# Expert-phase token numbers: loaded by DMA from the DRAM row buffer into a deeper `ids` ring, replacing the GpSimd copies

A Trainium2 kernel in raw Bass, reviewed for correctness before it was run.

## The reference

~~~python
import numpy as np
import jax
import jax.numpy as jnp
def _softmax(x, axis=-1):
    return jax.nn.softmax(x, axis=axis)
def _gelu(x):
    return jax.nn.gelu(x, approximate=True)
def _silu(x):
    return jax.nn.silu(x)
def _sigmoid(x):
    return jax.nn.sigmoid(x)
def _layernorm(x, axis=-1, eps=1e-05):
    m = jnp.mean(x, axis=axis, keepdims=True)
    v = jnp.var(x, axis=axis, keepdims=True)
    return (x - m) / jnp.sqrt(v + eps)
def _scatter_add(tgt, idx, src, axis=0):
    return tgt.at[idx].add(src)
def _segment_sum(src, seg, n):
    return jax.ops.segment_sum(src, seg, n)
kernel_name = 'mk_seq_postln_d1_jaxref_r4_702da6'
def setup_inputs(seed: int=0):
    np.random.seed(seed)
    _w = jnp.asarray
    def _L0_attn_setup():
        import jax, jax.numpy as jnp
        import numpy as np
        B, T, D = (4, 512, 256)
        def ste_sign(x):
            return jax.lax.stop_gradient(jnp.sign(x) - x) + x
        key = jax.random.key(seed)
        kx, kq, kk, kv = jax.random.split(key, 4)
        return {'x': jax.random.normal(kx, (B, T, D), dtype=jnp.float32), 'bv_q': jax.random.normal(kq, (D,), dtype=jnp.float32) * 0.02, 'bv_k': jax.random.normal(kk, (D,), dtype=jnp.float32) * 0.02, 'bv_v': jax.random.normal(kv, (D,), dtype=jnp.float32) * 0.02}
    _L0_attn_in = _L0_attn_setup()
    def _L0_ffn_setup():
        import math
        import jax, jax.numpy as jnp
        import numpy as np
        CAPACITY_FACTOR = 1.25
        key = jax.random.key(seed)
        ks = jax.random.split(key, 5)
        B, S, H, F, E = (4, 1024, 256, 256, 32)
        scale_in = 1.0 / math.sqrt(H)
        scale_mid = 1.0 / math.sqrt(F)
        return {'x': jax.random.normal(ks[0], (B, S, H), dtype=jnp.float32), 'w_router': jax.random.normal(ks[1], (H, E), dtype=jnp.float32) * scale_in, 'w_gate': jax.random.normal(ks[2], (E, H, F), dtype=jnp.float32) * scale_in, 'w_up': jax.random.normal(ks[3], (E, H, F), dtype=jnp.float32) * scale_in, 'w_down': jax.random.normal(ks[4], (E, F, H), dtype=jnp.float32) * scale_mid}
    _L0_ffn_in = _L0_ffn_setup()
    _d = {'L0_attn_x': _L0_attn_in['x'], 'L0_attn_bv_q': _L0_attn_in['bv_q'], 'L0_attn_bv_k': _L0_attn_in['bv_k'], 'L0_attn_bv_v': _L0_attn_in['bv_v'], 'L0_ffn_w_router': _L0_ffn_in['w_router'], 'L0_ffn_w_gate': _L0_ffn_in['w_gate'], 'L0_ffn_w_up': _L0_ffn_in['w_up'], 'L0_ffn_w_down': _L0_ffn_in['w_down']}
    _x0 = _d['L0_attn_x']
    _d['L0_attn_x'] = jax.random.normal(jax.random.fold_in(jax.random.key(seed), 1), (4, 2048, 256), dtype=_x0.dtype)
    del _x0
    return _d
def reference(L0_attn_x, L0_attn_bv_q, L0_attn_bv_k, L0_attn_bv_v, L0_ffn_w_router, L0_ffn_w_gate, L0_ffn_w_up, L0_ffn_w_down):
    def _L0_attn_ref(x, bv_q, bv_k, bv_v):
        import jax, jax.numpy as jnp
        import numpy as np
        B, T, D = (4, 512, 256)
        def ste_sign(x):
            return jax.lax.stop_gradient(jnp.sign(x) - x) + x
        d = x.shape[-1]
        scale = d ** (-0.5)
        bq = ste_sign(bv_q)
        bk = ste_sign(bv_k)
        bv = ste_sign(bv_v)
        Q = ste_sign(x * bq)
        K = ste_sign(x * bk)
        V = x * bv
        scores = jnp.einsum('btd,bsd->bts', Q, K) * scale
        t = x.shape[1]
        causal = jnp.tril(jnp.ones((t, t), dtype=bool))
        scores = jnp.where(causal, scores, -jnp.inf)
        attn = jax.nn.sigmoid(scores * 4.0)
        attn = jnp.where(causal, attn, 0.0)
        return jnp.einsum('bts,bsd->btd', attn, V)
    def _L0_ffn_ref(x, w_router, w_gate, w_up, w_down):
        import math
        import jax, jax.numpy as jnp
        import numpy as np
        CAPACITY_FACTOR = 1.25
        B, S, H = x.shape
        E = w_gate.shape[0]
        T = B * S
        C = int(math.ceil(CAPACITY_FACTOR * T / E))
        xt = x.reshape(T, H)
        logits = xt @ w_router
        probs = jax.nn.softmax(logits, axis=-1)
        top1 = jnp.argmax(probs, axis=-1)
        gate = jnp.take_along_axis(probs, top1[:, None], axis=1)[:, 0]
        onehot = jax.nn.one_hot(top1, E, dtype=jnp.int32)
        pos = jnp.cumsum(onehot, axis=0)[jnp.arange(T), top1] - 1
        accepted = pos < C
        slot = jnp.where(accepted, top1 * C + pos, E * C)
        buf = jnp.zeros((E * C + 1, H), dtype=x.dtype).at[slot].set(xt)
        buf = buf[:E * C].reshape(E, C, H)
        g = jnp.einsum('ech,ehf->ecf', buf, w_gate)
        u = jnp.einsum('ech,ehf->ecf', buf, w_up)
        y = jnp.einsum('ecf,efh->ech', jax.nn.silu(g) * u, w_down)
        out_tok = y.reshape(E * C, H)[jnp.clip(slot, 0, E * C - 1)]
        out_tok = jnp.where(accepted[:, None], out_tok * gate[:, None], 0.0)
        return (xt + out_tok).reshape(B, S, H)
    x = L0_attn_x
    x = _layernorm(x + _L0_attn_ref(x, L0_attn_bv_q, L0_attn_bv_k, L0_attn_bv_v), axis=-1)
    x = _layernorm(x + _L0_ffn_ref(x, L0_ffn_w_router, L0_ffn_w_gate, L0_ffn_w_up, L0_ffn_w_down), axis=-1)
    return x
_drawn_inputs = setup_inputs
def setup_inputs(seed=0):
    import zlib
    import numpy as np
    out = dict(_drawn_inputs(seed))
    spreads = {}
    factors = {}
    for name, (base, spread) in spreads.items():
        noise = np.random.default_rng([zlib.crc32(name.encode()), seed]).standard_normal(out[name].shape)
        drawn = base * np.exp(spread * noise) if base else spread * noise
        out[name] = jnp.asarray(drawn.astype(out[name].dtype))
    for name, factor in factors.items():
        out[name] = (out[name] * factor).astype(out[name].dtype)
    return out
~~~

## The kernel before

This version passed the check below.

Parts that the change does not touch are left out, as marked.

~~~python
from contextlib import ExitStack
import numpy as np
import concourse.bass as bass
from concourse import mybir
ALU = mybir.AluOpType
ACT = mybir.ActivationFunctionType
AX_X = mybir.AxisListType.X
F32 = mybir.dt.float32
F32R = mybir.dt.float32r
BF16 = mybir.dt.bfloat16
U32 = mybir.dt.uint32
P = 128
EPS = 1e-5
MASKED = -30000.0
SKIP = 65536.0
NOBODY = 1 << 20
GT = 4
GQ = GT * P
WRING = 5
SB = 4
PV = SB
SUM = {0: (4, 4), 1: (13, 13), 2: (23, 24), 3: (40, 40)}
STATS = {3: 1, 0: 6, 1: 17, 2: 25}
NORM = {3: (6, 6, 7, 7), 0: (10, 11, 11, 11), 1: (21, 22, 23, 23), 2: (30, 31, 31, 32)}
TURN = {3: 5, 0: 11, 1: 20, 2: 29}
COPY = {3: 9, 0: 14, 1: 23, 2: 33}
ROUTE = {3: 6, 0: 12, 1: 24, 2: 30}
LCOPY = {3: 9, 0: 16, 1: 28, 2: 34}
LTURN = {3: 6, 0: 13, 1: 26, 2: 31}
PICK = {3: 9, 0: 16, 1: 29, 2: 33}
COUNT = {3: 8, 0: 17, 1: 28, 2: 34}
EXPS = {3: 14, 0: 18, 1: 31, 2: 35}
PLACE = {3: 11, 0: 20, 1: 30, 2: 38}
GATE = {3: (14, 15), 0: (18, 19), 1: (30, 30), 2: (37, 39)}
AHEAD = (0, 1)
SIGN = {2: 0, 3: 17, 0: 25, 1: 37}
PREP = {2: 6, 3: 17, 0: 35, 1: 36}
QUERY = {2: 7, 3: 20, 0: 26, 1: 39}
KEY = {1: (1, 3), 2: (8, 10), 3: (24, 24), 0: (31, 33)}
VHIGH = {2: 13, 3: 26, 0: 34, 1: 39}
def kernel_body(nc, x, bv_q, bv_k, bv_v, w_router, w_gate, w_up, w_down, out):
    B, T, D = x.shape
    E, _, F = w_gate.shape
    NT = B * T // P
    NG = T // GQ
    DC, FC = D // P, F // P
    N_TOK = B * T
    CAP = -(-5 * N_TOK // (4 * E))
    ROW = D + 2
    CT = -(-CAP // P)
    CFULL = CAP // P
    CREST = CAP - CFULL * P
    SLOTS = E * CAP
    ZR = 2
    assert NG == 4 and DC == 2 and FC == 2 and NT == 64 and CREST > 0 and E == 32
    STEPS = [(g, j) for g in range(NG) for j in range(GT * g + GT)]
    OFF = [0, 4, 12, 24]
    NS = len(STEPS)
    END = [OFF[g] + GT * g + GT for g in range(NG)]
    U = 4
    assert (E - 4) % U == 0
    out_rows = out.rearrange("b t d -> (b t) d")
    buf = nc.dram_tensor("expert_rows", [SLOTS, ROW], F32)
    buf_rows = buf.ap()
    with ExitStack() as ctx:
        def sb(name, shape, dt):
            return ctx.enter_context(nc.sbuf_tensor(name, shape, dt))
        def sem(name):
            return ctx.enter_context(nc.semaphore(name))
        ps = ctx.enter_context(nc.psum_tensor("ps", [P, 8, 512], F32))
# ... lines 71 to 75 left out
        iota_d = sb("iota_d", [P, GT, E], F32)
        tok = sb("tok", [P, GT], U32)
        mhalf = sb("mhalf", [P, GT], F32)
        mone = sb("mone", [P, GT], F32)
# ... lines 80 to 90 left out
        a_buf = sb("a_buf", [P, FC * CAP], F32)
        hl_ring = sb("hl_ring", [P, 2, WRING, GQ], F32R)
        res_even = sb("res", [P, GT, D], F32)
        stats = sb("stats", [P, 2, GT, 6], F32)
        mv = sb("mv", [P, GT, 2], F32)
        small = sb("small", [P, 8, GT], F32)
        xrow = sb("xrow", [P, 2, GT, ROW], F32)
        alone = sb("alone", [P, 2, GT, D], F32)
        x1_t = sb("x1_t", [P, DC, GQ], F32)
        lg_t = sb("lg_t", [P, P], F32)
        top = sb("top", [P, GT], F32)
        topd = sb("topd", [P, GT], F32)
        hot = sb("hot", [P, 2, GT + 1, E], BF16)
        below = sb("below", [P, GT, E], F32)
        sg = sb("sg", [P, 2, GT, E], F32)
        quot = sb("quot", [P, GT, E], F32)
        pm = sb("pm", [P, GT, E], F32)
        rt = sb("rt", [P, 2, GT], F32)
        slot = sb("slot", [P, 2, GT], U32)
        raw = xall[:, 0:6 * U, :].rearrange("p (s k) f -> p s k f", k=6)
        WK = 5
        w_h, w_l = (v_hl[:, n, 0:WK * 3, :].rearrange("p (s k) f -> p s k f", s=3) for n in range(2))
        r_flat = hl_ring[:, :, :, :].rearrange("p a r t -> p (a r t)")
        XN = DC * 2 * CAP
        x_h, x_l = (r_flat[:, n * 2 * XN:(n + 1) * 2 * XN].rearrange("p (s k t) -> p s k t", s=2, t=2 * CAP)
                    for n in range(2))
        HN = FC * CAP
        act_s = a_buf[:, 0:HN].rearrange("p (k t) -> p k t", k=FC)
        act_h = sb("act_h", [P, 2, CAP + CREST], F32)
        act_r = sb("act_r", [P, 2, 2, CAP + CREST], F32R)
        xs = sb("xs", [P, U, CT, ROW], F32)
        zero = xs[:, 0, :, :].rearrange("p a w -> p (a w)")[:, 0:ZR * ROW]
        RO = CT * ROW
        res_odd = xs[:, :, :, :].rearrange("p s t w -> p (s t w)")[:, RO:RO + GT * D]\
            .rearrange("p (i d) -> p i d", d=D)
        res = (res_even, res_odd)
        z = sb("z", [P, 2, CT, D], F32)
        v_f32 = z[:, :, :, :].rearrange("p a t d -> p (a t) d")[:, 0:GT, :]
        zst = sb("zst", [P, CT, 6], F32)
        zmv = sb("zmv", [P, 2, CT, 2], F32)
        zrs = sb("zrs", [P, 2, 4, CT], F32)
        zq = sb("zq", [P, 5, CT], F32)
        ids = sb("ids", [P, U, CT], U32)
        o_s = alone[:, :, 0:CT, :]
        x_in = [sem(f"x_in{q}") for q in range(NG)]
        bvec_in = sem("bvec_in")
        bv_row_in = sem("bv_row_in")
        w_r_in = sem("w_r_in")
        zero_step = sem("zero_step")
        zero_out = sem("zero_out")
        consts = sem("consts")
        consts_step = sem("consts_step")
        table_ready = sem("table_ready")
        bsgn_ready = sem("bsgn_ready")
        bv_row_ready = sem("bv_row_ready")
        qksgn_ready = sem("qksgn_ready")
        sgn_ready = sem("sgn_ready")
        vs_ready = sem("vs_ready")
        vs_first = sem("vs_first")
        vh_first = sem("vh_first")
        v_first = sem("v_first")
        vh_ready = sem("vh_ready")
        v_ready = sem("v_ready")
        sgn_turned = sem("sgn_turned")
        qt_ready = sem("qt_ready")
        qt_in = sem("qt_in")
        kt_ready = sem("kt_ready")
        key_first = sem("key_first")
        scores_ready = sem("scores_ready")
        a_ready = sem("a_ready")
        ah_ready = sem("ah_ready")
        al_ready = sem("al_ready")
        pv_done = sem("pv_done")
        res_ready = sem("res_ready")
        stats_step = sem("stats_step")
        mv_ready = sem("mv_ready")
        rstd_step = sem("rstd_step")
        x1_ready = sem("x1_ready")
        x1_late = sem("x1_late")
        x1_turned = sem("x1_turned")
        x1t_ready = sem("x1t_ready")
        x1t_late = sem("x1t_late")
        lgt_done = sem("lgt_done")
        lgt_ready = sem("lgt_ready")
        logits_done = sem("logits_done")
        route_step = sem("route_step")
        hot_ready = sem("hot_ready")
        below_ready = sem("below_ready")
        sg_ready = sem("sg_ready")
        counts_done = sem("counts_done")
        pos_read = sem("pos_read")
        seen_ready = sem("seen_ready")
        gate_step = sem("gate_step")
        gate_ready = sem("gate_ready")
        slot_ready = sem("slot_ready")
        tok_step = sem("tok_step")
        alone_ready = sem("alone_ready")
        alone_out = [sem(f"alone_out{i}") for i in range(2)]
        scattered = [sem(f"scattered{i}") for i in range(2)]
        raw_in = [sem(f"raw_in{i}") for i in range(U)]
        xs_in = [sem(f"xs_in{i}") for i in range(U)]
        rest_in = [sem(f"rest_in{i}") for i in range(U)]
        xs_turned = sem("xs_turned")
        xh_ready = sem("xh_ready")
        xl_ready = sem("xl_ready")
        wh_ready = sem("wh_ready")
        wl_ready = sem("wl_ready")
        silu_ready = sem("silu_ready")
        pad_ready = sem("pad_ready")
        hp_ready = sem("hp_ready")
        hh_ready = sem("hh_ready")
        hl_ready = sem("hl_ready")
        h_ready = sem("h_ready")
        gu_done = sem("gu_done")
        y_done = sem("y_done")
        z_step = sem("z_step")
        zst_step = sem("zst_step")
        zmv_clear = sem("zmv_clear")
        zmv_ready = sem("zmv_ready")
        zr_step = sem("zr_step")
        zrs_ready = sem("zrs_ready")
        zq_step = sem("zq_step")
        root_ready = sem("root_ready")
        ids_half = sem("ids_half")
        ids_ready = sem("ids_ready")
        os_ready = sem("os_ready")
        os_out = [sem(f"os_out{i}") for i in range(2)]
        def atleast(eng, s, value, settle=False):
            if isinstance(value, int) and value <= 0:
                return
            if settle and not isinstance(value, int):
                value = eng.to_reg(value)
                eng.wait_ge(consts, 10)
            eng.wait_ge(s, value)
        block = ctx.enter_context(nc.Block())
        M0, M1 = 6, 7
        RN = 8
        logits = ps[:, M0, 0:GT * E].rearrange("p (i e) -> p i e", e=E)
        own_pos, over = (ps[:, M0, (GT + n) * E:(GT + n) * E + GT] for n in range(2))
        def x1_by_act(G, tiles):
            return G * GT + (min(tiles, GT // 2) if isinstance(G, int) and G == B * NG - 1 else tiles)
        def tiles_of(e):
            return range(CFULL + e % 2)
        def tiles_to(e):
            return (2 * CFULL + 1) * (e // 2) + CFULL * (e % 2)
        def turned_cols(e):
            return (e % 2) * CAP, (e % 2) * CAP + CAP
        def pair_tile_cols(e, t):
            if t == CFULL:
                return (0, P) if e % 2 else (CFULL * P, CFULL * P + P)
            lo = t * P + (e % 2) * P
            return lo, lo + P
        def own_cols(e):
            return (e % 2) * CREST, (e % 2) * CREST + CAP
        def cols(k):
            g, j = STEPS[k]
            return g, j, max(0, j - GT * g) * P
        @block.sync
        def _(sp):
            def load_x(b, q):
                src = x[b, q * GQ:(q + 1) * GQ, :].rearrange("(i p) d -> p i d", p=P)
                sp.dma_start(xall[:, bass.ds(b * (T // P) + GT * q, GT), :], src).then_inc(x_in[q], 16)
            load_x(0, 0)
            sp.dma_start(bv_row[:, :], bv_v.partition_broadcast(P)).then_inc(bv_row_in, 16)
            for n, v in enumerate((bv_q, bv_k)):
                sp.dma_start(bvec[:, n, :], v.rearrange("(c p) -> p c", p=P),
                             allow_slow_non_contiguous=True).then_inc(bvec_in, 16)
            load_x(0, 1)
            sp.dma_start(w_r[:, :, :], w_router.rearrange("(c p) e -> p c e", p=P)).then_inc(w_r_in, 16)
            for q in range(2, NG):
                load_x(0, q)
            sp.wait_ge(zero_step, 3)
            zrows = buf_rows.rearrange("(n p r) w -> n p (r w)", p=P, r=ZR)
            for n in range(SLOTS // (P * ZR)):
                sp.dma_start(zrows[n], zero).then_inc(zero_out, 16)
            def store_alone(G, par):
                atleast(sp, alone_ready, G + 1)
                dst = out_rows[bass.ds(G * GQ, GQ), :].rearrange("(i p) d -> p i d", p=P)
                sp.dma_start(dst, alone[:, par, :, :]).then_inc(alone_out[par], 16)
            def turn_signs(b, q):
                sp.wait_ge(sgn_ready, b * NG + q + 1)
                sp.wait_ge(scores_ready, (b - 1) * NS + min(NS, OFF[3] + GT * q + GT))
                sp.dma_start(q_t[:, q, :, :].rearrange("p c (i t) -> p (c i) t", t=P),
                             sgn[:, :, :, :].rearrange("p c i d -> p (c i d)"), transpose=True).then_inc(qt_in, 16)
            def next_x(b, q):
                sp.wait_ge(v_ready, (b - 1) * NG + q + 1)
                sp.wait_ge(sgn_ready, (b - 1) * NG + q + 1)
                load_x(b, q)
            for b in range(1, B):
                G = (b - 1) * NG
                if b > 1:
                    turn_signs(b - 1, 2)
                    store_alone(G - 1, (NG - 1) % 2)
                next_x(b, 0)
                store_alone(G, 0)
                next_x(b, 1)
                if b > 1:
                    turn_signs(b - 1, 3)
                next_x(b, 2)
                store_alone(G + 1, 1)
                turn_signs(b, 0)
                next_x(b, 3)
                store_alone(G + 2, 0)
                turn_signs(b, 1)
            turn_signs(B - 1, 2)
            store_alone((B - 1) * NG - 1, (NG - 1) % 2)
            turn_signs(B - 1, 3)
            def load_raw(e, s):
                for n, w in enumerate((w_gate, w_up, w_down)):
                    sp.dma_start(raw[:, s, 2 * n:2 * n + 2, :],
                                 w[e].rearrange("(c p) f -> p c f", p=P)).then_inc(raw_in[s], 16)
            def load_xs(e):
                rows = buf_rows[e * CAP:e * CAP + CFULL * P, :]
                sp.dma_start(xs[:, e % U, 0:CFULL, :], rows.rearrange("(i p) w -> p i w", p=P))\
                    .then_inc(xs_in[e % U], 16)
            def load_rest(m):
                for h in range(2):
                    e = 2 * m + h
                    sp.dma_start(xs[h * CREST:(h + 1) * CREST, m % U, CFULL, :],
                                 buf_rows[e * CAP + CFULL * P:(e + 1) * CAP, :]).then_inc(rest_in[m % U], 16)
            last = (B - 1) * NG
            for s in range(U):
                sp.wait_ge(res_ready, 6 * (s + 1))
                load_raw(s, s)
            for q in range(NG - 1):
                store_alone(last + q, q % 2)
            for par in range(2):
                sp.wait_ge(scattered[par], 16 * GT * B * NG // 2)
            load_xs(0)
            sp.dma_start(xs[CREST:2 * CREST, 0, CFULL, :], buf_rows[CAP + CFULL * P:2 * CAP, :]).then_inc(rest_in[0], 16)
            load_xs(1)
            store_alone(last + NG - 1, (NG - 1) % 2)
            load_xs(2)
            load_rest(1)
            load_xs(3)
            load_rest(2)
            load_rest(3)
            for e in range(E - U):
                sp.wait_ge(z_step, tiles_to(e + 1))
                sp.wait_ge(ids_ready, e + 1)
                load_xs(e + U)
                if e % 2 and e // 2 + U < E // 2:
                    load_rest(e // 2 + U)
                sp.wait_ge(wh_ready, e + 1)
                sp.wait_ge(wl_ready, e + 1)
                sp.wait_ge(y_done, (e + 1) * CT)
                load_raw(e + U, e % U)
            for par in range(2):
                sp.wait_ge(alone_out[par], 16 * B * NG // 2)
        @block.gpsimd
        def _(pool):
            g_ = nc.gpsimd
            g_.memset(zero, 0.0).then_inc(zero_step, 1)
            pool.wait_ge(zero_step, 1)
            g_.memset(zero.rearrange("p (r w) -> p r w", w=ROW)[:, :, D + 1].bitcast(U32), NOBODY)\
                .then_inc(zero_step, 2)
            g_.memset(ident[:, :], 0.0).then_inc(consts_step, 1)
            g_.memset(identb[:, :], 0.0).then_inc(consts_step, 1)
            g_.memset(tri[:, :], 1.0).then_inc(consts_step, 1)
            g_.memset(maskb[:, :], 0.0).then_inc(consts_step, 1)
            g_.memset(onesb[:, :], 1.0).then_inc(consts, 1)
            g_.memset(mhalf[:, :], -0.5).then_inc(consts, 1)
            g_.memset(mone[:, :], -1.0).then_inc(consts, 1)
            g_.memset(spare[:, :], 0.0).then_inc(consts, 1)
            pool.wait_ge(consts_step, 4)
            for m in (ident, identb):
                g_.affine_select(out=m[:, :], in_=m[:, :], compare_op=ALU.not_equal, fill=1.0, base=0,
                                 pattern=[[-1, P]], channel_multiplier=1).then_inc(consts, 1)
            g_.affine_select(out=tri[:, :], in_=tri[:, :], compare_op=ALU.is_ge, fill=0.0, base=0,
                             pattern=[[1, P]], channel_multiplier=-1).then_inc(consts, 1)
            g_.affine_select(out=maskb[:, :], in_=maskb[:, :], compare_op=ALU.is_ge, fill=MASKED, base=0,
                             pattern=[[1, P]], channel_multiplier=-1).then_inc(consts, 1)
            g_.iota(iota_d[:, :, :], pattern=[[0, GT], [-1, E]], base=E, channel_multiplier=0,
                    allow_small_or_imprecise_dtypes=True).then_inc(consts, 1)
            g_.iota(tok[:, :], pattern=[[P, GT]], base=0, channel_multiplier=1,
                    allow_small_or_imprecise_dtypes=True).then_inc(consts, 1)
            def values_signed(b, q):
                atleast(pool, x_in[q], (b + 1) * 16, settle=True)
                atleast(pool, v_ready, b * NG + q, settle=True)
                g_.tensor_tensor(v_f32, xall[:, bass.ds(b * (T // P) + GT * q, GT), :],
                                 bv_row[:, :].unsqueeze(1).broadcast_to([P, GT, D]), ALU.mult).then_inc(vs_ready, 1)
            def values_low(b, q):
                sl = slice(GT * q, GT * q + GT)
                atleast(pool, vh_ready, b * NG + q + 1, settle=True)
                g_.tensor_tensor(v_hl[:, 1, sl, :], v_f32, v_hl[:, 0, sl, :].bitcast(F32), ALU.subtract)\
                    .then_inc(v_ready, 1)
            def rstd(G, par):
                atleast(pool, mv_ready, (G + 1) * GT, settle=True)
                atleast(pool, alone_ready, G, settle=True)
                base = G * RN
# ... lines 381 to 402 left out
            def token_numbers(G, par):
                g_.tensor_copy(xrow[:, par, :, D + 1].bitcast(U32), tok[:, :]).then_inc(tok_step, 1)
                atleast(pool, tok_step, G * 2 + 1, settle=True)
                g_.tensor_scalar(tok[:, :], tok[:, :], float(GQ), None, ALU.add).then_inc(tok_step, 1)
                atleast(pool, tok_step, G * 2 + 2, settle=True)
            def scatter(G, par):
                atleast(pool, gate_ready, G + 1, settle=True)
                atleast(pool, slot_ready, G + 1, settle=True)
                for i in range(GT):
                    g_.indirect_dma_start(
                        out=buf_rows, out_offset=bass.IndirectOffsetOnAxis(ap=slot[:, par, i:i + 1], axis=0),
                        in_=xrow[:, par, i, :], in_offset=None, bounds_check=SLOTS - 1,
                        oob_is_err=False).then_inc(scattered[par], 16)
# ... lines 416 to 424 left out
                values_low(b, 2)
                rows_alone(n, 2 * b, 0)
                token_numbers(n, 0)
                if not first:
                    scatter(n - 1, 1)
                rstd(n + 1, 1)
                values_signed(b, 3)
                if first:
                    pool.wait_ge(zero_out, 16 * (SLOTS // (P * ZR)))
                rows_alone(n + 1, 2 * b, 1)
                token_numbers(n + 1, 1)
                scatter(n, 0)
                rstd(n + 2, 0)
                values_low(b, 3)
                if not last:
                    values_signed(b + 1, 0)
                rows_alone(n + 2, 2 * b + 1, 0)
                token_numbers(n + 2, 0)
                scatter(n + 1, 1)
                if not last:
                    values_low(b + 1, 0)
                    pool.wait_ge(gate_step, 3 * (n + 2) + 2)
                    values_signed(b + 1, 1)
                if not last:
                    scatter(n + 2, 0)
            pool.wait_ge(consts, 10)
            pool.wait_ge(bv_row_ready, 1)
            pool.wait_ge(x_in[0], 16)
            g_.tensor_tensor(v_f32[:, 0:1, :], xall[:, 0:1, :], bv_row[:, :].unsqueeze(1), ALU.mult)\
                .then_inc(vs_first, 1)
            pool.wait_ge(key_first, 1)
            g_.tensor_tensor(v_f32[:, 1:GT, :], xall[:, 1:GT, :],
                             bv_row[:, :].unsqueeze(1).broadcast_to([P, GT - 1, D]), ALU.mult).then_inc(vs_ready, 1)
            pool.wait_ge(v_first, 1)
            pool.wait_ge(v_ready, 1)
            values_signed(0, 1)
            values_low(0, 1)
            batch(0, True, False)
            for b in range(1, B - 1):
                batch(b, False, False)
            batch(B - 1, False, True)
            last = (B - 1) * NG
            def numbers(R, n):
                e, p = R * U + n, n % 2
                pool.wait_ge(xs_in[e % U], 16 * (e // U + 1))
                atleast(pool, os_out[p], 16 * (CFULL + p) * (e // 2 - 1))
                g_.tensor_copy(ids[:, e % U, 0:CFULL], xs[:, e % U, 0:CFULL, D + 1].bitcast(U32)).then_inc(ids_half, 1)
                if p == 1:
                    m = e // 2
                    pool.wait_ge(rest_in[m % U], 32 * (m // U + 1))
                    g_.tensor_copy(ids[:, e % U, CFULL:CT], xs[:, m % U, CFULL:CT, D + 1].bitcast(U32))\
                        .then_inc(ids_half, 1)
                pool.wait_ge(ids_half, 3 * (e // 2) + 1 + 2 * p)
                pool.sem_inc(ids_ready, 1)
            def second_rstd(R, n):
                e, p = R * U + n, n % 2
                ct = CFULL + p
                pool.wait_ge(zmv_ready, tiles_to(e + 1))
                g_.tensor_scalar(zrs[:, p, 0, 0:ct], zmv[:, p, 0:ct, 1], EPS / 4, None, ALU.add).then_inc(zr_step, 1)
                g_.tensor_tensor(zrs[:, p, 3, 0:ct], zmv[:, p, 0:ct, 0], mone[:, 0:ct], ALU.mult).then_inc(zr_step, 1)
                pool.wait_ge(zr_step, 3 * e + 2)
                g_.tensor_tensor(zrs[:, p, 1, 0:ct], zrs[:, p, 0, 0:ct], mhalf[:, 0:ct], ALU.pow)\
                    .then_inc(zr_step, 1)
                pool.wait_ge(zr_step, 3 * e + 3)
                g_.tensor_tensor(zrs[:, p, 2, 0:ct], zrs[:, p, 3, 0:ct], zrs[:, p, 1, 0:ct], ALU.mult)\
                    .then_inc(zrs_ready, 1)
            def store(R, n, tiles):
                e, p = R * U + n, n % 2
                pool.wait_ge(ids_ready, e + 1)
                for t in tiles:
                    pool.wait_ge(os_ready, tiles_to(e) + t + 1)
                    g_.indirect_dma_start(
                        out=out_rows, out_offset=bass.IndirectOffsetOnAxis(ap=ids[:, e % U, t:t + 1], axis=0),
                        in_=o_s[:, p, t, :], in_offset=None, bounds_check=N_TOK - 1,
                        oob_is_err=False).then_inc(os_out[p], 16)
            rstd(last + 3, 1)
            scatter(last + 2, 0)
            pool.wait_ge(x1_ready, x1_by_act(last + 3, GT))
            pool.wait_ge(x1_late, GT // 2)
            token_numbers(last + 3, 1)
            scatter(last + 3, 1)
            rows_alone(last + 3, 2 * B - 1, 1)
            def turn(R, n):
                if n >= 3:
                    store(R, n - 3, range(1))
                if n >= 2:
                    second_rstd(R, n - 2)
                numbers(R, n)
                if n >= 3:
                    store(R, n - 3, tiles_of(n - 3)[1:])
            turn(0, 0)
            turn(0, 1)
            turn(0, 2)
            for par in range(2):
                pool.wait_ge(alone_out[par], 16 * B * NG // 2)
            for R in range((E - 4) // U):
                for n in range(3, 3 + U):
                    turn(R, n)
            RL = (E - 4) // U
            turn(RL, 3)
            store(RL, 1, range(1))
            second_rstd(RL, 2)
            store(RL, 1, tiles_of(1)[1:])
            store(RL, 2, tiles_of(2))
            store(RL, 3, tiles_of(3))
            for par in range(2):
                pool.wait_ge(os_out[par], 16 * (CFULL + par) * E // 2)
        @block.scalar
        def _(act):
            s_ = nc.scalar
            act.wait_ge(consts, 10)
            s_.activation(spare[:, :], spare[:, :], ACT.Sigmoid).then_inc(table_ready, 1)
            def signs(b, q):
                act.wait_ge(x_in[q], (b + 1) * 16)
                if b > 0:
                    atleast(act, qt_in, 16 * ((b - 1) * NG + q))
                atleast(act, sgn_turned, min(b * NG + q, NG))
                s_.activation(sgn[:, :, :, :].rearrange("p c i d -> p i c d"),
                              xall[:, bass.ds(b * (T // P) + GT * q, GT), :].rearrange("p i (c d) -> p i c d", d=P),
                              ACT.Sign)\
                    .then_inc(sgn_ready, 1)
            def values_high(b, q):
                act.wait_ge(vs_ready, b * NG + q + 1)
                atleast(act, pv_done, (b - 1) * NS + OFF[3] + GT * q + GT)
                s_.activation(v_hl[:, 0, GT * q:GT * q + GT, :], v_f32, ACT.Copy).then_inc(vh_ready, 1)
            def weights(b, k):
                g, j, lo = cols(k)
                n = b * NS + k
                act.wait_ge(scores_ready, n + 1)
                atleast(act, pv_done, n - WRING + 1)
# ... lines 555 to 578 left out
            def high_weights(R, n):
                e, s, p = R * U + n, n % U, n % 2
                act.wait_ge(raw_in[s], 48 * (R + n // U + 1))
                atleast(act, y_done, CT * (e - 2))
                atleast(act, wl_ready, e - 2)
                s_.activation(w_h[:, e % 3, :, :], raw[:, s, 0:WK, :], ACT.Copy).then_inc(wh_ready, 1)
# ... lines 585 to 636 left out
            for par in range(2):
                act.wait_ge(scattered[par], 16 * GT * B * NG // 2)
            act.dma_start(xs[0:CREST, 0, CFULL, :], buf_rows[CFULL * P:CAP, :]).then_inc(rest_in[0], 16)
            def high_x(R, n):
                e, p = R * U + n, n % 2
# ... lines 642 to 645 left out
                if p == 0:
                    s_.activation(x_h[:, e // 2 % 2, :, 0:CFULL * P + P], ps[:, 0:DC, 0:CFULL * P + P], ACT.Copy)\
                        .then_inc(xh_ready, 1)
                else:
                    s_.activation(x_h[:, e // 2 % 2, :, hi - CFULL * P:hi], ps[:, 0:DC, 0:CFULL * P], ACT.Copy)\
                        .then_inc(xh_ready, 1)
            def silu(R, n, f):
# ... lines 653 to 656 left out
            def high_hidden(R, n):
                e, p = R * U + n, n % 2
                lo, hi = own_cols(e)
                act.wait_ge(hp_ready, e + 1)
                atleast(act, y_done, (e - 1) * CT)
                s_.activation(act_r[:, p, 0, lo:hi], ps[:, 3, 0:CAP], ACT.Copy).then_inc(hh_ready, 1)
            def second_norm(R, n):
                e, p = R * U + n, n % 2
                act.wait_ge(zrs_ready, e + 1)
                atleast(act, os_out[p], 16 * (CFULL + p) * (e // 2))
                for t in tiles_of(e):
                    s_.activation(o_s[:, p, t, :], z[:, p, t, :], ACT.Identity,
# ... lines 669 to 687 left out
            RL = (E - 4) // U
# ... lines 689 to 697 left out
        def _(pe):
# ... lines 699 to 774 left out
            def counts(G):
                pe.wait_ge(hot_ready, G + 1)
                pe.wait_ge(seen_ready, G + 1)
                rows = hot[:, G % 2, :, :]
                mm(logits, tri[:, :], rows[:, 0:GT, :], start=True, stop=False, skip_group_check=True)
                for h in range(GT - 1):
                    mm(logits[:, h + 1:GT, :], onesb[:, :],
                       rows[:, h, :].unsqueeze(1).broadcast_to([P, GT - 1 - h, E]), start=False, stop=False,
                       skip_group_check=True)
                mm(logits, onesb[:, :], rows[:, GT, :].unsqueeze(1).broadcast_to([P, GT, E]), start=False, stop=True,
                   skip_group_check=True).then_inc(counts_done, 1)
            def batch(b, first, last):
                for k in range(NS):
# ... lines 788 to 800 left out
                    for g in (3, 0, 1, 2):
                        if g == 3 and first:
                            continue
                        G = (b - 1 if g == 3 else b) * NG + g
# ... lines 805 to 830 left out
            G = B * NG - 1
# ... lines 832 to 848 left out
            def turn_x(R, n):
                e = R * U + n
                m = e // 2
                pe.wait_ge(xs_in[e % U], 16 * (e // U + 1))
                atleast(pe, xh_ready, e)
                atleast(pe, xl_ready, e)
                for c in range(DC):
                    for t in range(CFULL):
                        last = nc.tensor.transpose(ps[:, c, t * P:(t + 1) * P], xs[:, e % U, t, c * P:(c + 1) * P],
                                                   ident[:, :])
                if e % 2 == 0:
                    pe.wait_ge(rest_in[m % U], 32 * (m // U + 1))
                    for c in range(DC):
                        last = nc.tensor.transpose(ps[:, c, CFULL * P:CT * P], xs[:, m % U, CFULL, c * P:(c + 1) * P],
                                                   ident[:, :])
                last.then_inc(xs_turned, 1)
# ... lines 865 to 887 left out
            def down(R, n):
# ... lines 889 to 893 left out
                wh, wl = w_h[:, e % 3, 4, :], w_l[:, e % 3, 4, :]
                for t in range(CT):
                    bank, side = 6 + t // 2, slice((t % 2) * D, (t % 2 + 1) * D)
                    lo, hi = pair_tile_cols(e, t)
                    o = ps[:, bank, side]
                    mm(o, act_r[:, p, 0, lo:hi], wh, start=(t < CFULL or p == 0), stop=False, skip_group_check=True)
                    mm(o, act_r[:, p, 0, lo:hi], wl, start=False, stop=False, skip_group_check=True)
                    mm(o, act_r[:, p, 1, lo:hi], wh, start=False, stop=False, skip_group_check=True)
# ... lines 902 to 921 left out
            RL = (E - 4) // U
# ... lines 923 to 926 left out
        def _(dve):
# ... lines 928 to 930 left out
            v_.memset(hot[:, 0, GT, :], 0.0).then_inc(seen_ready, 1)
            v_.memset(act_r[:, 0, :, CAP:CAP + CREST].bitcast(F32), 0.0).then_inc(pad_ready, 1)
            v_.memset(act_r[:, 1, :, 0:CREST].bitcast(F32), 0.0).then_inc(pad_ready, 1)
            v_.memset(act_h[:, 0, CAP:CAP + CREST], 0.0).then_inc(pad_ready, 1)
            v_.memset(act_h[:, 1, 0:CREST], 0.0).then_inc(pad_ready, 1)
            dve.wait_ge(qksgn_ready, 1)
            dve.wait_ge(consts, 10)
# ... lines 938 to 973 left out
            SN = 7
# ... lines 975 to 995 left out
            def place(G, par):
                base = G * SN + 4
                dve.wait_ge(counts_done, G + 1)
                v_.tensor_tensor(pm[:, :, :], hot[:, G % 2, 0:GT, :], logits, ALU.mult).then_inc(pos_read, 1)
                with nc.allow_low_precision("whole numbers up to 64 are exact"):
                    v_.tensor_reduce(hot[:, 1 - G % 2, GT, :], hot[:, G % 2, :, :].rearrange("p i e -> p e i"), AX_X,
                                     ALU.add).then_inc(seen_ready, 1)
# ... lines 1003 to 1054 left out
            def batch(b, first, last):
                for k in range(NS):
# ... lines 1057 to 1069 left out
                    for g in (3, 0, 1, 2):
                        if g == 3 and first:
                            continue
                        G = (b - 1 if g == 3 else b) * NG + g
# ... lines 1074 to 1100 left out
            G = B * NG - 1
# ... lines 1102 to 1120 left out
            def low_x(R, n):
                e, p = R * U + n, n % 2
                dve.wait_ge(xh_ready, e + 1)
                atleast(dve, gu_done, FC * (e - 2))
                w = CFULL * P + P if p == 0 else CFULL * P
                lo = 0 if p == 0 else 2 * CAP - w
                v_.tensor_tensor(x_l[:, e // 2 % 2, :, lo:lo + w], ps[:, 0:DC, 0:w],
                                 x_h[:, e // 2 % 2, :, lo:lo + w].bitcast(F32), ALU.subtract).then_inc(xl_ready, 1)
            def hidden(R, n, f):
# ... lines 1130 to 1134 left out
                else:
                    atleast(dve, y_done, (e - 1) * CT)
                    lo, hi = own_cols(e)
                    v_.tensor_tensor(act_h[:, p, lo:hi], act_s[:, f, :], up, ALU.mult).then_inc(h_ready, 1)
# ... lines 1139 to 1147 left out
            def combine(R, n):
                e, p = R * U + n, n % 2
                m = e // 2
                atleast(dve, os_ready, tiles_to(e - 1) if e > 0 else 0)
                dve.wait_ge(xs_in[e % U], 16 * (e // U + 1))
                if p == 1:
                    dve.wait_ge(rest_in[m % U], 32 * (m // U + 1))
                for t in tiles_of(e):
                    rows = xs[:, m % U if t == CFULL else e % U, t, :]
                    dve.wait_ge(y_done, e * CT + min(CT, t // 2 * 2 + 2))
                    v_.scalar_tensor_tensor(out=z[:, p, t, :], in0=ps[:, 6 + t // 2, (t % 2) * D:(t % 2 + 1) * D],
                                            scalar=rows[:, D:D + 1], in1=rows[:, 0:D],
                                            op0=ALU.mult, op1=ALU.add).then_inc(z_step, 1)
                    if t > 0:
# ... lines 1162 to 1183 left out
            RL = (E - 4) // U
# ... lines 1185 to 1202 left out
_INS = ["L0_attn_x", "L0_attn_bv_q", "L0_attn_bv_k", "L0_attn_bv_v", "L0_ffn_w_router", "L0_ffn_w_gate",
        "L0_ffn_w_up", "L0_ffn_w_down"]
_OUTS = [((4, 2048, 256), "float32")]
def kernel(**inputs):
# ... lines 1207 to 1212 left out
    for name in _INS:
        a = _np.ascontiguousarray(inputs[name])
        arrays[f"in_{name}_dram"] = a
        args.append(nc.dram_tensor(f"in_{name}_dram", a.shape, _mybir.dt.from_np(a.dtype), kind="ExternalInput").ap())
    for i, (shape, dtype) in enumerate(_OUTS):
        dt = _mybir.dt.from_np(_np.dtype(dtype))
        args.append(nc.dram_tensor(f"out_{i}_dram", shape, dt, kind="ExternalOutput").ap())
# ... lines 1220 to 1224 left out
~~~

## The change

The second phase needs each expert row's token number as the offset of the indirect store to `out`. Instead of GpSimd copying the numbers out of `xs`, the sync queue now loads the token column of `expert_rows` directly into `ids`. The ring grows to `NIDS = 2 * U` slots with one semaphore per slot, so loads can run well ahead of the stores. This takes `numbers` off the GpSimd chain and lets `xs` be refilled without waiting for GpSimd.

~~~diff
--- before.py
+++ after.py
@@ -129,9 +129,10 @@
         zst = sb("zst", [P, CT, 6], F32)
         zmv = sb("zmv", [P, 2, CT, 2], F32)
         zrs = sb("zrs", [P, 2, 4, CT], F32)
         zq = sb("zq", [P, 5, CT], F32)
-        ids = sb("ids", [P, U, CT], U32)
+        NIDS = 2 * U
+        ids = sb("ids", [P, NIDS, CT], U32)
         o_s = alone[:, :, 0:CT, :]
         x_in = [sem(f"x_in{q}") for q in range(NG)]
         bvec_in = sem("bvec_in")
         bv_row_in = sem("bv_row_in")
@@ -210,10 +211,9 @@
         zr_step = sem("zr_step")
         zrs_ready = sem("zrs_ready")
         zq_step = sem("zq_step")
         root_ready = sem("root_ready")
-        ids_half = sem("ids_half")
-        ids_ready = sem("ids_ready")
+        ids_in = [sem(f"ids_in{i}") for i in range(NIDS)]
         os_ready = sem("os_ready")
         os_out = [sem(f"os_out{i}") for i in range(2)]
         def atleast(eng, s, value, settle=False):
             if isinstance(value, int) and value <= 0:
@@ -302,8 +302,18 @@
             def load_xs(e):
                 rows = buf_rows[e * CAP:e * CAP + CFULL * P, :]
                 sp.dma_start(xs[:, e % U, 0:CFULL, :], rows.rearrange("(i p) w -> p i w", p=P))\
                     .then_inc(xs_in[e % U], 16)
+            def load_ids(e):
+                o = e % NIDS
+                sp.dma_start(ids[:, o, 0:CFULL],
+                             buf_rows[e * CAP:e * CAP + CFULL * P, D + 1:D + 2].bitcast(U32)
+                             .rearrange("(i p) w -> p (i w)", p=P), allow_slow_non_contiguous=True).then_inc(ids_in[o], 16)
+                if e % 2:
+                    for h in range(2):
+                        rows = buf_rows[(e - 1 + h) * CAP + CFULL * P:(e + h) * CAP, D + 1:D + 2].bitcast(U32)
+                        sp.dma_start(ids[h * CREST:(h + 1) * CREST, o, CFULL:CT], rows,
+                                     allow_slow_non_contiguous=True).then_inc(ids_in[o], 16)
             def load_rest(m):
                 for h in range(2):
                     e = 2 * m + h
                     sp.dma_start(xs[h * CREST:(h + 1) * CREST, m % U, CFULL, :],
@@ -324,18 +334,21 @@
             load_rest(1)
             load_xs(3)
             load_rest(2)
             load_rest(3)
+            for e in range(U):
+                load_ids(e)
             for e in range(E - U):
                 sp.wait_ge(z_step, tiles_to(e + 1))
-                sp.wait_ge(ids_ready, e + 1)
                 load_xs(e + U)
                 if e % 2 and e // 2 + U < E // 2:
                     load_rest(e // 2 + U)
                 sp.wait_ge(wh_ready, e + 1)
                 sp.wait_ge(wl_ready, e + 1)
                 sp.wait_ge(y_done, (e + 1) * CT)
                 load_raw(e + U, e % U)
+                atleast(sp, os_out[e % 2], 16 * (CFULL + e % 2) * (e // 2 - 1))
+                load_ids(e + U)
             for par in range(2):
                 sp.wait_ge(alone_out[par], 16 * B * NG // 2)
         @block.gpsimd
         def _(pool):
@@ -463,20 +476,8 @@
             for b in range(1, B - 1):
                 batch(b, False, False)
             batch(B - 1, False, True)
             last = (B - 1) * NG
-            def numbers(R, n):
-                e, p = R * U + n, n % 2
-                pool.wait_ge(xs_in[e % U], 16 * (e // U + 1))
-                atleast(pool, os_out[p], 16 * (CFULL + p) * (e // 2 - 1))
-                g_.tensor_copy(ids[:, e % U, 0:CFULL], xs[:, e % U, 0:CFULL, D + 1].bitcast(U32)).then_inc(ids_half, 1)
-                if p == 1:
-                    m = e // 2
-                    pool.wait_ge(rest_in[m % U], 32 * (m // U + 1))
-                    g_.tensor_copy(ids[:, e % U, CFULL:CT], xs[:, m % U, CFULL:CT, D + 1].bitcast(U32))\
-                        .then_inc(ids_half, 1)
-                pool.wait_ge(ids_half, 3 * (e // 2) + 1 + 2 * p)
-                pool.sem_inc(ids_ready, 1)
             def second_rstd(R, n):
                 e, p = R * U + n, n % 2
                 ct = CFULL + p
                 pool.wait_ge(zmv_ready, tiles_to(e + 1))
@@ -489,9 +490,9 @@
                 g_.tensor_tensor(zrs[:, p, 2, 0:ct], zrs[:, p, 3, 0:ct], zrs[:, p, 1, 0:ct], ALU.mult)\
                     .then_inc(zrs_ready, 1)
             def store(R, n, tiles):
                 e, p = R * U + n, n % 2
-                pool.wait_ge(ids_ready, e + 1)
+                pool.wait_ge(ids_in[e % NIDS], 16 * (1 + 2 * p) * (e // NIDS + 1))
                 for t in tiles:
                     pool.wait_ge(os_ready, tiles_to(e) + t + 1)
                     g_.indirect_dma_start(
                         out=out_rows, out_offset=bass.IndirectOffsetOnAxis(ap=ids[:, e % U, t:t + 1], axis=0),
@@ -508,9 +509,8 @@
                 if n >= 3:
                     store(R, n - 3, range(1))
                 if n >= 2:
                     second_rstd(R, n - 2)
-                numbers(R, n)
                 if n >= 3:
                     store(R, n - 3, tiles_of(n - 3)[1:])
             turn(0, 0)
             turn(0, 1)
~~~

## The check

The check is the build for the chip, then a run in the instruction-level simulator with its race detector on. The run must end, and the outputs must be finite and agree with the reference within bounds. The ways it can end:

A. it passes
B. a data race: two accesses to the same memory (SBUF, PSUM or DRAM) that nothing orders, a PSUM bank conflict among them
C. a semaphore race: a wait that different increments can meet, or an increment or clear that is not ordered with a wait and can change what the wait sees
D. deadlock or hang: instructions wait on each other for ever, whether the build finds the cycle, the simulator stops, or the run times out
E. NaN or inf turns up in an output or on the way
F. wrong values: finite, but they differ from the reference by more than the check allows
G. a read of memory that was never written or still holds another tile's data, or an access out of bounds
H. the build refuses the kernel: no space, an operand or instruction that the hardware rules do not allow, or a check of the builder such as low-precision accumulation
I. the chip stops the program with an error

## The review, before the run

Constants: CAP = 320, CFULL = 2, CREST = 64, CT = 3, U = 4, NIDS = 8, E = 32.

**`ids` slots: least trust.** The writer is `load_ids(e)`, which uses `o = e % NIDS` and signals `ids_in[o]`. The reader is `store`. It waits on `ids_in[e % NIDS]`, but its offsets are `ap=ids[:, e % U, t:t + 1]`, a line the change leaves alone. The wait and the read agree only when e % 8 < 4.

- Expert 4: `load_ids(4)` fills slot 4 and `store` waits `ids_in[4] >= 16`. The indirect DMA then takes its offsets from slot 0.
- The next writer of slot 0 is `load_ids(8)`, issued in the SP loop at e = 4. Its guard is `os_out[0] >= 16 * 2 * (4 // 2 - 1) = 32`, which is `store(0)` only.
- The other SP waits in that trip are `z_step`, `wh_ready`, `wl_ready` and `y_done` for expert 4. All of them come before expert 4's second norm, and so before `store(4)`.
- In the other direction, `store(4)` waits on `ids_in[4]` and `os_ready`. Neither depends on `load_ids(8)` landing; only `store(8)` waits for that.

The DMA write of slot 0 and the offset read of slot 0 are therefore unordered. The same holds for slots 1 to 3 (`load_ids(9..11)` against `store(5..7)`), and again at e = 12..15 and 20..23. For e = 28..31 no later load exists, but the offsets are stale.

Values are wrong as well. If slot 0 still holds expert 0's numbers, expert 4's rows land on expert 0's tokens. If expert 8's numbers have arrived, they land on expert 8's. Expert 4's own tokens keep the `alone` rows. Slots 4 to 7 are never read. The race detector should report before any comparison of outputs.

**Counts on `ids_in`.** An even expert issues one DMA (16) and an odd expert three (48). The wait `16 * (1 + 2 * p) * (e // NIDS + 1)` matches, since NIDS is even and a slot keeps its parity. `load_ids(e + 8)` follows completion of `store(e)`, which waited for the earlier generation, so generations do not mix.

**`os_out` waited on from SP.** The value covers parity-p stores up to e − 4. `store(e - 2)` needs `os_ready` from `second_norm(e - 2)`, which itself waits for those same stores. Later increments cannot meet the wait early, so there is no semaphore race.

**Removed `ids_ready` wait before `load_xs`.** GpSimd no longer reads `xs` in this phase. The last reader is `combine`, covered by `z_step >= tiles_to(e + 1)`. Safe.

**DRAM source.** SP waits for the full `scattered` counts before any load, and the scatters follow `zero_out`. Safe.

**Shapes.** The full part is [128, 2] on both sides. For odd e the rests are 64 rows from e − 1 and 64 from e, placed on partitions 0–63 and 64–127 as in `load_rest`. Column D + 1 is the token number, bitcast between 4-byte types. `allow_slow_non_contiguous` is set. Merging `(i w)` with w = 1 is a small build risk.

**Uninitialised reads.** Slots 0 to 3 are all loaded, including the rest column of odd slots, and odd experts read only odd slots. Safe.

**Deadlock.** SP at trip e waits for `store(e - 4)`, whose inputs were issued in earlier trips. Loads reach expert 31 at e = 27. Safe.

**Space and semaphores.** `ids` grows from 48 to 96 bytes per partition. There are six more semaphores in all, and the listed ones stay below the 256 on the core, of which some are reserved.

**Order lost with `numbers`.** `second_rstd` still follows the previous same-parity store in GpSimd order, so reuse of `zrs` is unchanged.

The remaining doubt is whether the detector records the offset operand of an indirect DMA as a read. If it does not, the run ends with misplaced rows.

Chances: A 2%, B 68%, C 2%, D 1%, E 1%, F 21%, G 2%, H 3%, I 0%.

Forecast: B

## The result

The version failed with a data race.

~~~text
RaceCondition: Single-core race (core 0)
READ(ids) without proper synchronization with prior op WRITE(ids) that updates ids_in0 to 32, but this READ only waited on ids_in0 >= 16. The prior op is SDMA packets on HWDGE queue of SP (qSPDynamicHW) engines 0,1,2,3,4,5,6,7,8,9,10,11,12,13,14,15 (#151 on engine 0).
Prior Instruction I-295 :  SP DMACopy wait:S[os_out0]>=32 out=[dt.uint32@ids_set:[[24, 128], [1, 2], [1, 1]]] in=[dt.uint32@expert_rows_set+660737:[[258, 128], [33024, 2], [1, 1]]] queue=qSPDynamicHW mode=Copy oob_is_err=True cce_op=AluOpType.bypass single_packet=False ant_dge_precooked=True  update:S[ids_in0]+=16
Current Instruction I-1380 :  PL DMACopy out=[dt.float32@out_0_dram_set:[[256, 8192], [1, 256]]] in=[dt.float32@alone_set:[[2048, 128], [1, 256]], dt.uint32@ids_set:[[24, 128], [1, 1]], R[Pool_val_8191_1378]] queue=qPoolDynamic mode=Copy oob_is_err=False cce_op=AluOpType.bypass single_packet=False ant_dge_precooked=False  update:S[os_out0]+=16
~~~

## The repair

A later version passed the same check. Against the failing version:

~~~diff
--- before.py
+++ after.py
@@ -489,19 +489,19 @@
                 pool.wait_ge(zr_step, 3 * e + 3)
                 g_.tensor_tensor(zrs[:, p, 2, 0:ct], zrs[:, p, 3, 0:ct], zrs[:, p, 1, 0:ct], ALU.mult)\
                     .then_inc(zrs_ready, 1)
             def store(R, n, tiles):
                 e, p = R * U + n, n % 2
                 pool.wait_ge(ids_in[e % NIDS], 16 * (1 + 2 * p) * (e // NIDS + 1))
                 for t in tiles:
                     pool.wait_ge(os_ready, tiles_to(e) + t + 1)
                     g_.indirect_dma_start(
-                        out=out_rows, out_offset=bass.IndirectOffsetOnAxis(ap=ids[:, e % U, t:t + 1], axis=0),
+                        out=out_rows, out_offset=bass.IndirectOffsetOnAxis(ap=ids[:, e % NIDS, t:t + 1], axis=0),
                         in_=o_s[:, p, t, :], in_offset=None, bounds_check=N_TOK - 1,
                         oob_is_err=False).then_inc(os_out[p], 16)
             rstd(last + 3, 1)
             scatter(last + 2, 0)
             pool.wait_ge(x1_ready, x1_by_act(last + 3, GT))
             pool.wait_ge(x1_late, GT // 2)
             token_numbers(last + 3, 1)
             scatter(last + 3, 1)
             rows_alone(last + 3, 2 * B - 1, 1)
~~~

## Why

**The fault.** The change gave `ids` eight slots (`NIDS = 2 * U`, U = 4) and moved the writer and the semaphores to the new length. `load_ids` writes `ids[:, o, ...]` with `o = e % NIDS` and increments `ids_in[o]`. `store` waits on `ids_in[e % NIDS]`, but it still takes its offsets from `ap=ids[:, e % U, t:t + 1]`. For every expert with e % 8 in 4..7, the wait covers one slot and the read goes to another.

**The message, counted out.**
- The prior write reads `expert_rows_set+660737`. A row is 258 words, and 660737 = 2560 · 258 + 257. Row 2560 is 8 · 320, the first row of expert 8, and 257 is column D + 1.
- It writes `ids_set` at offset 0 (slot 0) and brings `ids_in0` to 32. `load_ids(0)` gave the first 16, so this is `load_ids(8)`.
- Its wait `S[os_out0]>=32` is the guard of SP trip e = 4: 16 · 2 · (4 // 2 − 1) = 32.
- The current read takes `ids_set` at offset 0, and its data comes from `alone_set` at offset 0. That is an even expert, tile 0, with e % U = 0.
- It cannot be `store(0)`, because `load_ids(8)` waited for both of that store's DMAs. `store(8)` would have waited for `ids_in0 >= 32`. The read is therefore tile 0 of `store(4)`. Its own wait was on `ids_in[4]`, and the last wait on `ids_in0` in GpSimd order was `store(0)`'s, for 16.

**Order of events.** In trip e = 4, SP passes `z_step`, `wh_ready`, `wl_ready` and `y_done` for expert 4, then the `os_out` guard, and issues `load_ids(8)` into slot 0. Separately, GpSimd reaches `store(4)` after `ids_in[4] >= 16` and `os_ready`. Nothing makes that read wait for the new load to land. The guard of 32 does not cover `store(4)` either, so the load does not wait for the read.

**The repair.** The only changed line reads `ap=ids[:, e % NIDS, t:t + 1]`. It cures the fault rather than quieting the check.
- `store(4)` now reads slot 4, which `load_ids(4)` wrote and `ids_in[4] >= 16` covers.
- The next writer of slot 4 is `load_ids(12)` in trip e = 8. Its guard is 16 · 2 · (8 // 2 − 1) = 96, which is the stores of experts 0, 2 and 4. The reuse guard written for eight slots now protects the slot that is actually read.
- The offsets are now also the right expert's.

The rest of the change stays as it was in the version that passed: the strided loads, the increments of 16 or 48 per expert, the guard on `os_out`, and the dropped `ids_ready` wait before `load_xs`. None of these had to change for the version to pass.

**Not settled.** The run stopped at the race, so the wrong outputs were not shown (not run). By the code they would be wrong in either order. Slots 4 to 7 are never read, so experts 4–7, 12–15, 20–23 and 28–31 never use their own token numbers. Synchronising the wrong read without changing its index would leave that in place (not run).

## On a chip

By the code it would do harm on a chip: the rows of half the experts would be stored under another expert's token numbers, whichever of the old or the new numbers slot 0 to 3 holds at that moment. The race adds uncertainty about which numbers those are, since the DMA page of the Trainium skill says that only a completed semaphore count tells that a DMA's data has landed. No chip run is shown.

## The review in hindsight

The review was right, down to the pair of instructions. The deciding step was to set the wait and the read of `store` side by side and note that they "agree only when e % 8 < 4". It then took one expert where they differ, found the next writer of the slot really read, and evaluated its guard: "`os_out[0] >= 16 * 2 * (4 // 2 - 1) = 32`, which is `store(0)` only". The tool's message shows the same guard value and the same slot.

It also separated the race from the wrong values and said which would be reported first. Its remaining doubt, whether the detector records the offset operand of an indirect DMA as a read, is answered by the message, which lists `ids_set` among the inputs of the current instruction.

One small gap is in the consequences. In the order where expert 8's numbers have already landed, `store(8)` later writes those same tokens again with the correct rows. The lasting damage in that order is that expert 4's own tokens never receive theirs. This does not affect the forecast.

## What to carry to other kernels

When a ring changes length, list every index into it: the write, the semaphore chosen for the wait, the read, and the guard before reuse. The write, the wait and the read must name the same slot, and the guard must cover the last read of the slot about to be overwritten. Work through at least one use beyond the shorter of the two lengths, and one reuse of a slot, because the uses before that agree under both moduli and show nothing. A wait on one slot's load semaphore does not cover a later load into another slot, so compare the slot in the wait with the slot in the operand.
